# A change to a kernel

A Trainium2 kernel in raw Bass. Each change is traced through the code before it is run; then its result is given, and at the end why.

## The inputs

From the reference program:

~~~python
kernel_name = 'mk_decoder_postln_d4_seqx_r8_5ed7bc'
~~~

The reference program's inputs, by name, type and shape:

~~~text
x: float32 [16, 256, 128]
ctx_1024: float32 [16, 64, 128]
mask_BxS2_bk0: bool [16, 64]
mask_BxS_bk0: bool [16, 256]
mask_Bx1x1xS2_ff0: float32 [16, 1, 1, 64]
L0_attn_W_f: float32 [128, 128]
L0_attn_b_f: float32 [128]
L0_attn_W_i: float32 [128, 128]
L0_attn_b_i: float32 [128]
L0_attn_W_h: float32 [128, 128]
L0_attn_b_h: float32 [128]
L0_xattn_Wq: float32 [128, 128]
L0_xattn_Wkv: float32 [256, 128]
L0_xattn_Wout: float32 [128, 128]
L0_xattn_bout: float32 [128]
L0_ffn_clip_x: float32 [1]
L0_ffn_clip_down: float32 [1]
L0_ffn_w_gate: float32 [352, 128]
L0_ffn_w_up: float32 [352, 128]
L0_ffn_w_down: float32 [128, 352]
L1_attn_Wq: float32 [128, 128]
L1_attn_bq: float32 [128]
L1_attn_Wk: float32 [128, 128]
L1_attn_bk: float32 [128]
L1_attn_Wv: float32 [128, 128]
L1_attn_bv: float32 [128]
L1_attn_Wo: float32 [128, 128]
L1_attn_bo: float32 [128]
L1_xattn_Wq: float32 [128, 1024]
L1_xattn_Wkv: float32 [128, 2048]
L1_xattn_Wout: float32 [1024, 128]
L1_xattn_bout: float32 [128]
L1_ffn_gate_w: float32 [8, 128]
L1_ffn_ln_w: float32 [128]
L1_ffn_ln_b: float32 [128]
L1_ffn_fc1s: float32 [8, 512, 128]
L1_ffn_b1s: float32 [8, 512]
L1_ffn_fc2s: float32 [8, 128, 512]
L1_ffn_b2s: float32 [8, 128]
L2_attn_in_proj: float32 [128, 64]
L2_attn_out_proj: float32 [64, 128]
L2_attn_frequencies: float32 [64]
L2_attn_decays: float32 [64]
L2_attn_ss_W: float32 [128, 128]
L2_attn_ss_b: float32 [128]
L2_attn_gate_W: float32 [128, 128]
L2_attn_gate_b: float32 [128]
L2_attn_fin_W: float32 [128, 128]
L2_attn_fin_b: float32 [128]
L2_xattn_Wq: float32 [128, 128]
L2_xattn_bq: float32 [128]
L2_xattn_Wk: float32 [128, 128]
L2_xattn_bk: float32 [128]
L2_xattn_Wv: float32 [128, 128]
L2_xattn_bv: float32 [128]
L2_xattn_Wo: float32 [128, 128]
L2_xattn_bo: float32 [128]
L2_ffn_rhs: float32 [128, 128]
L3_attn_Wq: float32 [128, 128]
L3_attn_bq: float32 [128]
L3_attn_Wk: float32 [128, 128]
L3_attn_bk: float32 [128]
L3_attn_Wv: float32 [128, 256]
L3_attn_bv: float32 [256]
L3_attn_Wg: float32 [128, 256]
L3_attn_bg: float32 [256]
L3_attn_Wo: float32 [256, 128]
L3_attn_bo: float32 [128]
L3_xattn_cq_w: float32 [128, 128]
L3_xattn_cq_b: float32 [128]
L3_xattn_ck_w: float32 [128, 128]
L3_xattn_ck_b: float32 [128]
L3_xattn_cv_w: float32 [128, 128]
L3_xattn_cv_b: float32 [128]
L3_xattn_co_w: float32 [128, 128]
L3_xattn_co_b: float32 [128]
L3_xattn_co_g: float32 [128]
L3_xattn_co_be: float32 [128]
L3_xattn_sq_w: float32 [128, 128]
L3_xattn_sq_b: float32 [128]
L3_xattn_sk_w: float32 [128, 128]
L3_xattn_sk_b: float32 [128]
L3_xattn_sv_w: float32 [128, 128]
L3_xattn_sv_b: float32 [128]
L3_xattn_so_w: float32 [128, 128]
L3_xattn_so_b: float32 [128]
L3_xattn_so_g: float32 [128]
L3_xattn_so_be: float32 [128]
L3_xattn_fi_w: float32 [128, 512]
L3_xattn_fi_b: float32 [512]
L3_xattn_fo_w: float32 [512, 128]
L3_xattn_fo_b: float32 [128]
L3_xattn_fo_g: float32 [128]
L3_xattn_fo_be: float32 [128]
L3_ffn_w1_w: float32 [512, 128]
L3_ffn_w1_s: float32 [512]
L3_ffn_w2_w: float32 [512, 128]
L3_ffn_w2_s: float32 [512]
L3_ffn_h1_w: float32 [512, 512]
L3_ffn_h1_s: float32 [512]
L3_ffn_h2_w: float32 [512, 512]
L3_ffn_h2_s: float32 [512]
L3_ffn_w3_w: float32 [128, 512]
L3_ffn_w3_s: float32 [128]
~~~

## The kernel

This version passes the check below. Parts that the changes do not touch are left out, as marked.

~~~python
from contextlib import ExitStack
import numpy as np
import concourse.bass as bass
from concourse import mybir
ALU = mybir.AluOpType
ACT = mybir.ActivationFunctionType
AX = mybir.AxisListType.X
F32 = mybir.dt.float32
BF16 = mybir.dt.bfloat16
U32 = mybir.dt.uint32
I32 = mybir.dt.int32
U8 = mybir.dt.uint8
P = 128
B, S, D = 16, 256, 128
KV = 64
H, DK = 16, 8
TOK = B * S
G = 2
T = G * S
NT = T // P
ITERS = B // G
# ... lines 22 to 26 left out
class Signals:
    def __init__(self, ctx, nc, name, **steps):
        self.name, self.sem, self.place, self.total, self.next = name, {}, {}, {}, {}
        for engine, names in steps.items():
            names = names.split()
            self.sem[engine] = ctx.enter_context(nc.semaphore(f"{name}_{engine}"))
# ... lines 33 to 35 left out
    def up(self, engine, step):
        assert self.place[engine, step] == self.next[engine], (self.name, engine, step)
        self.next[engine] = (self.next[engine] + 1) % self.total[engine]
        return self.sem[engine], 1
    def done(self, engine, step, n):
        return self.sem[engine], n * self.total[engine] + self.place[engine, step] + 1
# ... lines 42 to 59 left out
COLUMNS = ["ss_b", "gate_b", "fin_b", "l2x_bq", "l2x_bk", "l2x_bv", "l2x_bo", "ret_bq", "ret_bk", "ret_bqs", "ret_bks", "ret_bg0", "ret_bg1", "ret_bo",
# ... lines 61 to 73 left out
CH = 3
QG = 2 * CH + 1
TINY = 1e-30
class WeightQuant:
    def __init__(self, ctx, nc, mem, natural, scales):
        self.mem, self.natural, self.scales = mem, natural, scales
        self.sig = Signals(ctx, nc, "weights", dve="max min max_d min_d amax scale inv norm norm_d magic whole",
                           pe="first second", act="copy0 copy1 copy2")
    def dve(self, dve):
        m, sg, nat, sc = self.mem, self.sig, self.natural, self.scales
# ... lines 84 to 104 left out
        m, sg = self.mem, self.sig
# ... lines 106 to 114 left out
        m, sg = self.mem, self.sig
# ... lines 116 to 122 left out
class GlobalScale:
    def __init__(self, ctx, nc, name, buf, clip):
        self.buf, self.clip = buf, clip
        self.sig = Signals(ctx, nc, name, dve="max min amax product scale inv", pool="all", act="sigmoid")
    def act(self, act):
        act.activation(self.buf[:, 3:4], self.clip, ACT.Sigmoid).then_inc(*self.sig.up("act", "sigmoid"))
    def pool(self, pool):
        b = self.buf
        pool.wait_ge(*self.sig.done("dve", "amax", 0))
        pool.partition_all_reduce(b[:, 2:3], b[:, 0:1], P, bass.bass_isa.ReduceOp.max)\
            .then_inc(*self.sig.up("pool", "all"))
    def dve(self, dve, source, negated=False):
        b, sg = self.buf, self.sig
        first, second = source if negated else (source, source)
# ... lines 137 to 155 left out
class QuantUp:
    def __init__(self, ctx, nc, mem, xscale, wscales):
        self.mem, self.xscale, self.wscales = mem, xscale, wscales
        self.setup = Signals(ctx, nc, "up_setup", dve="scales run negative")
        self.sig = Signals(ctx, nc, "up", pe="p0 p1 p2", act="s0 s1 s2 save",
                           dve="q1 q2 q3 u0 n0 u1 n1 u2 n2")
# ... lines 162 to 174 left out
        m, sg = self.mem, self.sig
# ... lines 176 to 192 left out
        m, sg = self.mem, self.sig
# ... lines 194 to 200 left out
        m, sg = self.mem, self.sig
# ... lines 202 to 208 left out
class QuantDown:
    def __init__(self, ctx, nc, mem, hscale, wscales):
        self.mem, self.hscale, self.wscales = mem, hscale, wscales
        self.setup = Signals(ctx, nc, "down_setup", dve="scale")
# ... lines 213 to 225 left out
FC = FF // P
class Choice:
    CHUNKS = 4
    def __init__(self, ctx, nc, mem, probs, tri, bits, iota, token, block):
# ... lines 230 to 249 left out
        bank = m.Z[:, 0:n]
# ... lines 251 to 263 left out
        for it in range(BITS):
# ... lines 265 to 281 left out
        before, total, scan, out = (x.rearrange("p (t e) -> p t e", e=EXPERTS) for x in work)
# ... lines 283 to 363 left out
        for it in range(BITS):
# ... lines 365 to 392 left out
class Experts:
    ROW = D + EXPERTS
    BUFFERS = 3
    def __init__(self, ctx, nc, mem, w1, b1, w2, b2, gain, shift, rows, total):
# ... lines 397 to 475 left out
    def act(self, act):
# ... lines 477 to 483 left out
        def gelu(e):
            if e >= 2:
                act.wait_ge(*rs.done("pe", "o", e - 2))
            for c in range(FC):
                act.wait_ge(*hd.done("pe", f"h{c}", e))
                act.activation(self.hidden(e, c), m.S[c // 2][:, c % 2, :], ACT.Gelu_apprx_tanh,
                               bias=self.b1[:, e * FC + c:e * FC + c + 1]).then_inc(*hd.up("act", f"g{c}"))
# ... lines 491 to 493 left out
    def dve(self, dve):
        m, tk, rs = self.mem, self.take, self.res
        def moments(e):
# ... lines 497 to 534 left out
PAD = P + S
class LongKernel:
    def __init__(self, ctx, nc, mem, w, stored):
        self.mem, self.w, self.stored = mem, w, stored
        self.sig = Signals(ctx, nc, "long_kernel", pe="k", act="decay rate env sin",
                           dve="freq arg turns turns2 r1 r2 r3 abs quarter modes prod zero k")
    def act(self, act):
        w, m, sg = self.w, self.mem, self.sig
# ... lines 543 to 549 left out
    def dve(self, dve):
        w, m, sg = self.w, self.mem, self.sig
        arg, turns = m.mode_arg[:, :], m.mode_turns[:, :]
# ... lines 553 to 575 left out
    def pe(self, pe):
        m, sg = self.mem, self.sig
        pe.wait_ge(*sg.done("dve", "prod", 0))
        pe.matmul(m.Z[:, 0:S], m.mode_prod[:, :], m.mode_arg[:, :], start=True, stop=True).then_inc(*sg.up("pe", "k"))
# ... lines 580 to 582 left out
CHUNK = 8
ROUNDS = D // CHUNK // 2
class Convolution:
    def __init__(self, ctx, nc, mem):
        self.mem = mem
        self.toeplitz = [ctx.enter_context(nc.semaphore(f"toeplitz{i}")) for i in range(2)]
        self.sig = Signals(ctx, nc, "conv", pe="c0 c1", act="out0_0 out0_1 out1_0 out1_1")
    def sync(self, sp, it, source, i):
        first = (it * 2 + i) * CHUNK * PAD
        rows = bass.AP(source.tensor, first + 1, [[1, P], [PAD, CHUNK], [1, S]])
        sp.dma_start(self.mem.toeplitz[i], rows).then_inc(self.toeplitz[i], 16)
    def pe(self, pe, it):
        m = self.mem
        x = m.x_tok.rearrange("p (b f d) -> p f d b", f=2, d=D)
        for i in range(2):
            pe.wait_ge(self.toeplitz[i], it * 16 + 16)
            out = m.S[i][:, 0, :]
            for ch in range(CHUNK):
                col = ch * B
# ... lines 602 to 609 left out
    def act(self, act, it):
        m = self.mem
        out = m.conv_tok.rearrange("p (b f d) -> p f d b", f=2, d=D)
        for i in range(2):
            act.wait_ge(*self.sig.done("pe", f"c{i}", it))
            for f in range(2):
                h = it * (2 * CHUNK) + i * CHUNK
                act.activation(out[:, f, bass.ds(h, CHUNK), :], m.S[i][:, 0, f * 128:f * 128 + CHUNK * B]
                               .rearrange("p (c b) -> p c b", b=B), ACT.Copy).then_inc(*self.sig.up("act", f"out{i}_{f}"))
SPARE = {0: 16, 1: 16, 2: 0, 3: 0}
SPARE_PAIR = {0: 16, 1: 17, 2: 0, 3: 1}
LAG = 3
def weave(ahead, behind, ticks, lag=LAG):
    for _ in range(lag):
        next(ahead)
    done, counts = object(), [lag, 0]
    live = [(1, behind), (0, ahead)]
    while live:
        for pair in list(live):
            if next(pair[1], done) is done:
                live.remove(pair)
            else:
# ... lines 632 to 637 stand in the diff
        self.sem = {engine: ctx.enter_context(nc.semaphore(f"{name}_{engine}")) for engine in engines}
        self.total, self.next = dict.fromkeys(engines, 0), dict.fromkeys(engines, 0)
class Section:
    def __init__(self, clock, **steps):
        self.clock, self.place = clock, {}
        for engine, names in steps.items():
            for step in names.split():
                self.place[engine, step] = clock.total[engine]
                clock.total[engine] += 1
    def up(self, engine, step):
        clock = self.clock
        assert self.place[engine, step] == clock.next[engine], (engine, step)
        clock.next[engine] = (clock.next[engine] + 1) % clock.total[engine]
        return clock.sem[engine], 1
    def done(self, engine, step, it):
        return self.clock.sem[engine], it * self.clock.total[engine] + self.place[engine, step] + 1
def each(count, *names):
    return " ".join(f"{name}{i}" for i in range(count) for name in names)
def idle(ticks):
    for _ in range(ticks):
        yield
# ... lines 659 to 664 left out
class LaneNorm:
    def __init__(self, clock, lane, biased=None):
        self.lane, self.biased = lane, biased
        self.sig = Section(clock, dve=tile_steps("stats", "aggr", "scaled"), pool="eps rstd", pe="first_features features",
                           act="first_out out" + " biased" * (biased is not None))
        self.halves = [("first_", slice(0, T // 2), range(0, NT // 2)), ("", slice(T // 2, T), range(NT // 2, NT))]
# ... lines 671 to 673 left out
        m, sg = self.lane, self.sig
# ... lines 675 to 688 left out
        m, sg = self.lane, self.sig
# ... lines 690 to 695 left out
        m, sg = self.lane, self.sig
        yield
        for (half, _, tiles), bank in zip(self.halves, (0, 1)):
# ... lines 699 to 704 left out
        m, sg = self.lane, self.sig
        out = m.xf[:, :] if out is None else out
        yield
        for (half, cols, _), bank in zip(self.halves, (0, 1)):
# ... lines 709 to 718 left out
class ExpertSum:
    def __init__(self, clock, lane):
        self.lane = lane
        self.sig = Section(clock, pool="xf", pe="z")
        self.loaded = clock.loaded
# ... lines 724 to 726 left out
    def pool(self, pool, x):
        pool.tensor_copy(self.lane.xf[:, :], x).then_inc(*self.sig.up("pool", "xf"))
        yield
    def pe(self, pe, n):
        m, sg = self.lane, self.sig
# ... lines 732 to 739 left out
    def z_ready(self, n):
        return self.sig.done("pe", "z", n)
class LaneReversal:
    def __init__(self, clock, lane, reverse):
        self.lane, self.reverse = lane, reverse
        self.sig = Section(clock, pe="turned", act="stored")
    def pe(self, pe, n, xs_ready):
        pe.wait_ge(*xs_ready)
        pe.matmul(self.lane.bank[:, 2, :], self.reverse, self.lane.xs[:, :, :].rearrange("p t d -> p (t d)"), start=True, stop=True)\
          .then_inc(*self.sig.up("pe", "turned"))
        yield
    def act(self, act, n, tokens):
        act.wait_ge(*self.sig.done("pe", "turned", n))
        act.activation(tokens, self.lane.bank[:, 2, :], ACT.Copy).then_inc(*self.sig.up("act", "stored"))
        yield
# ... lines 755 to 772 stand in the diff
            mm = pe.matmul(m.bank[:, 0, :], m.whole[0:r, QG + c, :], m.whole_h[0:r, c, :], start=(c == 0), stop=(c == CH - 1))
        mm.then_inc(*sg.up("pe", "product"))
# ... lines 775 to 792 stand in the diff
                                      "dil_part0_", "dil_part1_", "dil_part2_", "dil_part3_"))
    def local_keys(self, b, g):
        return self.lane.segkeys[:, b * SEGS + g, :]
    def peaks(self, pe, step):
        m = self.lane
        for p in range(2):
# ... lines 799 to 805 stand in the diff
        pe.matmul(bank[:, 0, :], w["q"], m.xf[:, :], start=True, stop=True).then_inc(*sg.up("pe", "q"))
        pe.matmul(bank[:, 1, :], w["k"], m.xf[:, :], start=True, stop=True).then_inc(*sg.up("pe", "k"))
# ... lines 808 to 817 left out
        mm.then_inc(*sg.up("pe", "vd"))
        yield
        for b in range(G):
            if b:
                pe.wait_ge(*sg.done("dve", f"norm{b - 1}", n))
            else:
                pe.wait_ge(*sg.done("act", "v1", n))
                pe.wait_ge(*sg.done("dve", f"vd{G - 1}", n))
# ... lines 826 to 865 left out
        for b in range(G):
# ... lines 867 to 888 left out
            pe.wait_ge(*sg.done("act", f"dil_exp{b}", n))
# ... lines 890 to 897 left out
            for i in range(2):
                out = bank[:, 0, i * P:(i + 1) * P]
                pe.matmul(out, m.heads[:, 2 * b + i, :], m.ident, start=True, stop=False)
                for g in range(SEGS):
# ... lines 902 to 908 stand in the diff
        m, sg = self.lane, self.sig
        bank = m.bank
        wide = bank[:, :, :].rearrange("p r c -> p (r c)")
        act.wait_ge(*sg.done("pe", "q", n))
        act.activation(m.qf[:, :], bank[:, 0, :], ACT.Identity, bias=self.bq).then_inc(*sg.up("act", "q"))
        act.wait_ge(*sg.done("pe", "v", n))
        for j in range(2):
# ... lines 916 to 921 stand in the diff
            act.wait_ge(*sg.done("pe", f"turned{b}", n))
            act.activation(m.weights, wide, ACT.Exp, scale=DK ** -0.5).then_inc(*sg.up("act", f"exp{b}"))
            yield
            act.wait_ge(*sg.done("pe", f"out{b}", n))
            act.activation(m.outT, bank[:, 0, :], ACT.Copy).then_inc(*sg.up("act", f"copied{b}"))
            yield from idle(2)
        for b in range(G):
            yield from idle(2)
            act.wait_ge(*sg.done("pe", f"dil_turned{b}", n))
            act.activation(m.weights, wide, ACT.Exp, scale=DK ** -0.5).then_inc(*sg.up("act", f"dil_exp{b}"))
            yield from idle(2)
            act.wait_ge(*sg.done("pe", f"dil_sum{b}", n))
            for i, (name, segs) in enumerate((("end", slice(0, SEGS, SEGS - 1)), ("middle", slice(1, SEGS - 1)))):
                act.activation(m.af[:, b * S:(b + 1) * S].rearrange("p (g k) -> p g k", k=SEG)[:, segs, :],
                               bank[:, 0, 0:S].rearrange("p (g k) -> p g k", k=SEG)[:, segs, :],
                               ACT.Identity, bias=self.bv2[:, i:i + 1]).then_inc(*sg.up("act", f"{name}{b}"))
# ... lines 938 to 944 left out
    def dve(self, dve, n):
        m, sg = self.lane, self.sig
        bank = m.bank
# ... lines 948 to 984 left out
        for b in range(G):
# ... lines 986 to 1001 left out
            dve.tensor_tensor(m.dil_recip, m.dil_recip, self.neighbours, ALU.mult).then_inc(*sg.up("dve", f"dil_weight{b}"))
            dve.wait_ge(*sg.done("dve", f"dil_weight{b}", n))
            for r in range(4):
                out = m.parts[:, r // 2, :, r % 2 * 64:(r % 2 + 1) * 64].rearrange("p g (h e) -> p h g e", e=DK)
                dve.tensor_tensor(out, sums[:, r, :, 0:DK].rearrange("p (h g) e -> p h g e", g=SEGS),
                                  recip[:, r, :].rearrange("p (h g) -> p h g", g=SEGS).unsqueeze(3).broadcast_to([P, 8, SEGS, DK]),
                                  ALU.mult).then_inc(*sg.up("dve", f"dil_part{r}_{b}"))
            yield from idle(2)
    TICKS = 1 + 10 * G
    def z_ready(self, n):
        return self.sig.done("pe", "z", n)
class LaneWide:
    def __init__(self, clock, lane, w, bias):
        self.lane, self.w, self.bias = lane, w, bias
# ... lines 1016 to 1047 stand in the diff
        pe.wait_ge(*sg.done("pool", "ctx", n))
        for kind, at, first in (("k", 0, 0), ("v", PAIRS * P, 2)):
            for half in range(2):
                pe.wait_ge(*sg.done("act" if half == 0 else "dve", f"q{4 + first + half}", n))
# ... lines 1052 to 1057 left out
        for b in range(G):
            if b == 0:
                pe.wait_ge(*sg.done("act", "v1", n))
# ... lines 1061 to 1088 left out
        for u in range(NT):
# ... lines 1090 to 1105 left out
            mm.then_inc(*sg.up("pe", f"out{u}"))
            if u + 2 < NT:
# ... lines 1108 to 1118 stand in the diff
            if p % 4 == 2:
                yield
# ... lines 1121 to 1130 left out
        def exp(u):
            act.wait_ge(*sg.done("dve", f"sub{u}", n))
            act.activation(m.prob[u % 2], m.prob[u % 2], ACT.Exp, scale=self.scale).then_inc(*sg.up("act", f"exp{u}"))
# ... lines 1134 to 1145 left out
        m, sg = self.lane, self.sig
        bank = m.bank
# ... lines 1148 to 1191 left out
    def z_ready(self, n):
        return self.sig.done("pe", f"out{NT - 1}", n)
class LaneGate:
    def __init__(self, clock, lane, w):
        self.lane, self.w = lane, w
        self.sig = Section(clock, pe="logits", dve="max sub sum recip prob", act="exp", pool="gates save")
# ... lines 1198 to 1207 left out
    def act(self, act, n):
        m, sg = self.lane, self.sig
        act.wait_ge(*sg.done("dve", "sub", n))
        act.activation(m.gate[:, :], m.gate[:, :], ACT.Exp).then_inc(*sg.up("act", "exp"))
        yield
    def dve(self, dve, n):
        m, sg = self.lane, self.sig
# ... lines 1215 to 1228 left out
        m, sg = self.lane, self.sig
# ... lines 1230 to 1236 left out
class GatedConvolution:
    def __init__(self, clock, lane, w, cols):
        self.lane, self.w, self.cols = lane, w, cols
        self.sig = Section(clock, pool="conv", pe="tokens gate ss z", act="af gate ss biased", dve="product")
    def pool(self, pool, n, conv):
        m, sg = self.lane, self.sig
        pool.tensor_copy(m.heads[:, :, :].rearrange("p t d -> p (t d)"), conv).then_inc(*sg.up("pool", "conv"))
        yield
    def pe(self, pe, n, x_ready):
        m, sg, w = self.lane, self.sig, self.w
# ... lines 1247 to 1259 left out
        m, sg = self.lane, self.sig
# ... lines 1261 to 1267 left out
    def dve(self, dve, n):
        m, sg = self.lane, self.sig
        yield
        dve.wait_ge(*sg.done("act", "ss", n))
        dve.tensor_tensor(m.work[2], m.work[0], m.work[1], ALU.mult).then_inc(*sg.up("dve", "product"))
    def z_ready(self, n):
        return self.sig.done("pe", "z", n)
class LaneCross:
    TICKS = 5 * G + 2
    def __init__(self, clock, lane):
        self.lane = lane
        self.sig = Section(clock, pool="blank", pe="q k v " + each(G, "scores", "peaks", "turned", "out", "back") + " z_tokens z",
                           act="q " + each(G, "exp", "copied") + " af",
                           dve="keys0 keys1 keys2 keys3 " + each(G, "v") + " "
                               + each(G, "max0_", "max1_", "query0_", "query1_", "recip", "norm"))
    def pe(self, pe, n, w, x_ready, ctx_ready, biased_ready, mask=False):
        m, sg = self.lane, self.sig
        bank = m.bank
# ... lines 1286 to 1346 left out
    def act(self, act, n, bq, bv, mask=False):
        m, sg = self.lane, self.sig
# ... lines 1349 to 1367 left out
    def pool(self, pool, n, free):
        m = self.lane
        pool.wait_ge(*free)
        m.carry(pool)
        pool.memset(m.peaks_all, 0.0).then_inc(*self.sig.up("pool", "blank"))
        yield from idle(self.TICKS)
    def dve(self, dve, n, key_bias):
        m, sg = self.lane, self.sig
        bank = m.bank
# ... lines 1377 to 1412 left out
    def z_ready(self, n):
        return self.sig.done("pe", "z", n)
class LaneRecurrent:
    TICKS = 4
    def __init__(self, clock, lane, w, cols):
        self.lane, self.w, self.cols = lane, w, cols
        self.sig = Section(clock, pe="f i h z", act="abs_f abs_i exp_f exp_i log_f log_i gate_f gate_i sig_h",
                           dve="min_f min_i sp_f sp_i diff min_h g u input " + each(G, "scan"))
    def pe(self, pe, n, x_ready):
        m, sg = self.lane, self.sig
# ... lines 1423 to 1430 left out
        m, sg = self.lane, self.sig
# ... lines 1432 to 1449 left out
        m, sg = self.lane, self.sig
# ... lines 1451 to 1478 left out
    def z_ready(self, n):
        return self.sig.done("pe", "z", n)
class TokenQuant:
    def __init__(self, clock, lane, row):
        self.lane, self.row = lane, row
        self.sig = Section(clock, pe="x product z", act="x",
                           dve="max min amax scale inv norm magic whole " + tile_steps("tok"))
    def dve(self, dve, n, xs_ready):
        m, sg, q = self.lane, self.sig, self.lane.token_scale
# ... lines 1488 to 1512 left out
        m, sg = self.lane, self.sig
# ... lines 1514 to 1532 left out
    def act(self, act, n):
        m, sg = self.lane, self.sig
        act.wait_ge(*sg.done("pe", "x", n))
        act.activation(m.whole_x[:, :], m.bank[:, 0, :], ACT.Copy).then_inc(*sg.up("act", "x"))
        yield from idle(2)
    def z_ready(self, n):
        return self.sig.done("pe", "z", n)
HV = 2 * DK
class Retention:
    TICKS = 2 + 3 * NT + 1
    def __init__(self, clock, lane, w, cols, v_bias):
        self.lane, self.w, self.cols, self.v_bias = lane, w, cols, v_bias
# ... lines 1545 to 1551 left out
        self.sig = Section(clock, pe="q qs k ks v g kt state " + each(NT, "scores", "out", "back") + " turned z",
                           act="v0 v1 g0 g1 kt" + act + f" root{last}", pool="v0 v1",
                           dve="cos_q sin_q q cos_k sin_k k " + tile_steps("masked_q") + " state" + dve
                               + f" var{last} total{last} recip{last} norm{last} c0 c1")
    def pe(self, pe, n, x_ready, biased_ready):
        m, sg, w = self.lane, self.sig, self.w
        bank = m.bank
# ... lines 1559 to 1623 left out
        m, sg = self.lane, self.sig
        bank = m.bank
# ... lines 1626 to 1653 left out
    def pool(self, pool, n):
        m, sg = self.lane, self.sig
        bias = self.v_bias.rearrange("p (h e) -> p h e", e=HV).unsqueeze(1).broadcast_to([P, 2, H, HV])
# ... lines 1657 to 1663 left out
        m, sg = self.lane, self.sig
# ... lines 1665 to 1741 left out
    def z_ready(self, n):
        return self.sig.done("pe", "z", n)
class SelfLayer:
    ORDER = [(b, j) for b in range(G) for j in (0, 2, 1, 3)]
    TICKS = 1 + 5 * len(ORDER) + 1
    def __init__(self, clock, lane, w, cols):
        self.lane, self.w, self.cols = lane, w, cols
        units = len(self.ORDER)
        self.sig = Section(clock, pe="k q v " + each(units, "scores", "row", "turned", "out", "back") + " z_tokens z",
                           act="k q v " + each(units, "exp", "copied") + " af", pool="blank",
                           dve="keys0 keys2 keys1 keys3 " + each(units, "max", "query", "recip", "norm"))
# ... lines 1753 to 1866 left out
    def z_ready(self, n):
        return self.sig.done("pe", "z", n)
class FeedForward:
    def __init__(self, clock, lane, w1, b1, w2):
        self.lane, self.w1, self.b1, self.w2 = lane, w1, b1, w2
        self.sig = Section(clock, pe="h0 h1 h2 h3 z", act="g0 g1 g2 g3")
# ... lines 1873 to 1889 left out
    def z_ready(self, n):
        return self.sig.done("pe", "z", n)
class SumLayer:
    def __init__(self, clock, lane):
        self.lane = lane
        self.sig = Section(clock, pe="z")
    def pe(self, pe, n, x_ready, xo_ready):
        m = self.lane
        pe.wait_ge(*x_ready)
        pe.wait_ge(*xo_ready)
        summed(pe, m.bank[:, 3, :], ((m.xf, m.ident), (m.xo, m.ident))).then_inc(*self.sig.up("pe", "z"))
    def z_ready(self, n):
        return self.sig.done("pe", "z", n)
class TernaryLayer:
    TICKS = 6
    def __init__(self, clock, lane, w, scale):
        self.lane, self.w, self.scale = lane, w, scale
        self.sig = Section(clock, pe="up0 up1 up2 up3 a0 a1 a2 a3 b0 b1 b2 b3 z",
                           act="silu0 silu1 silu2 silu3 a0 a1 a2 a3 b0 b1 b2 b3", dve="up0 up1 up2 up3")
# ... lines 1909 to 1961 left out
    def z_ready(self, n):
        return self.sig.done("pe", "z", n)
class Memory:
    pass
def decoder(nc, dram, out):
    with ExitStack() as ctx:
        m = Memory()
        def sb(name, shape, dt=F32):
            return ctx.enter_context(nc.sbuf_tensor(name, shape, dt))
        def sem(name):
            return ctx.enter_context(nc.semaphore(name))
# ... lines 1973 to 1982 left out
        col = {name: cols[:, i:i + 1] for i, name in enumerate(COLUMNS)}
# ... lines 1984 to 1997 left out
        weights = sb("weights", [P, 4, 1024])
        turned_out, smalls = sb("outT", [P, 512]), sb("smalls", [P, 256])
# ... lines 2000 to 2035 left out
        bv2 = sb("bv2", [P, 2])
# ... lines 2037 to 2085 left out
        def carry(pool):
            turn[0] = (turn[0] + 1) % 8
            pool.tensor_tensor(m.carrier["pool"][:, turn[0]:turn[0] + 1], m.eps4[:, 0:1], m.eps4[:, 0:1], ALU.add)
# ... lines 2089 to 2160 left out
        near, far = Memory(), Memory()
        for i, lane in enumerate((near, far)):
            lane.bank, lane.ident, lane.half2, lane.eps4, lane.minus_half = m.banks[i], m.ident, m.half2, m.eps4, m.minus_half
            lane.carry, lane.carry_product, lane.whole, lane.whole_h, lane.downscale = carry, carry_product, m.whole, m.whole_h, m.downscale[:, 0:1]
# ... lines 2165 to 2171 stand in the diff
        near.query, near.outT = spread[:, 2048:2560].rearrange("p (a q) -> p a q", a=2), spread[:, 2560:3072]
        near.parts = spread[:, 2048:3072].rearrange("p (i g d) -> p i g d", i=2, g=SEGS)
        near.peaks_all = spread[:, 3072:3584]
        near.peaks = near.peaks_all.rearrange("p (a i c) -> p a i c", a=2, i=2)
        near.dilvals = packs["wC"][:, 0:G * 8 * LaneSegment.BLOCK].rearrange("p (b c) -> p b c", b=G)
# ... lines 2177 to 2182 stand in the diff
        far.moments, far.rstd = smalls[:, 220:228].rearrange("p (t s) -> p t s", t=NT), smalls[:, 228:232]
        far.smax, far.rsum, far.carrier = smalls[:, 164:180], smalls[:, 180:196], smalls[:, 232:233]
        far.prob, far.probT = [weights[:, 2 + i, :] for i in range(2)], [spread[:, 3584:4096], m.states[:, :]]
        far.wide_q, far.wide_o = m.wide_q, m.wide_o
        far.wide_k = m.gates[:, 0:4, :].rearrange("p a t -> p (a t)").rearrange("p (c b j k) -> p c b j k", b=G, j=2, k=KV)
        far.wide_v = m.gates[:, 4:6, :].rearrange("p a (c k) -> p (a c) k", k=P)
        far.ctxd = m.ctxd[:, :, :, :].rearrange("p b i k -> p (b i k)")[:, 0:G * KV]
# ... lines 2190 to 2195 stand in the diff
        for lane in lanes:
            lane.reteps, lane.retvar, lane.retrstd = halves(lane, 64, H), halves(lane, 96, H), halves(lane, 128, H)
# ... lines 2198 to 2204 left out
        masks_loaded = sem("masks_loaded")
# ... lines 2206 to 2208 left out
        hscale = GlobalScale(ctx, nc, "hscale", hbuf, col["clip_h"])
# ... lines 2210 to 2244 left out
        def lane_pool(pool, i, it):
            g, lane = part[i], lanes[i]
            at = bass.ds(it * 2 * T + i * T, T)
            words = bass.ds(it * 2 * G * KV + i * G * KV, G * KV)
# ... lines 2249 to 2276 left out
        def lane_pe(pe, i, it):
# ... lines 2278 to 2280 left out
            def biased(k):
# ... lines 2282 to 2338 left out
        first = []
# ... lines 2340 to 2347 left out
        def first_pool(pool, i, it):
            g, lane = first[i], starts[i]
            words = bass.ds(it * 2 * G * KV + i * G * KV, G * KV)
# ... lines 2351 to 2375 left out
        def first_dve(dve, i, it):
            g = first[i]
            yield from g.recurrent.dve(dve, it)
            yield from idle(i * LAG)
# ... lines 2380 to 2432 stand in the diff
            yield from far_wide.dve(dve, it)
# ... lines 2434 to 2445 stand in the diff
            g, clock = Memory(), Clock(ctx, nc, f"end{i}")
            ends.append(g)
            clock.loaded = sem(f"end{i}_loaded")
            g.sum, g.norm, g.turn = ExpertSum(clock, lane), LaneNorm(clock, lane), LaneReversal(clock, lane, w["reverse"])
# ... lines 2450 to 2464 left out
        def end_dve(dve, i, it):
            yield
# ... lines 2467 to 2473 stand in the diff
        @block.sync
        def _(sp):
            sp.dma_start(packs["wA"][:, :], dram["wA"]).then_inc(loaded["wA"], 16)
            sp.dma_start(packs["wX"], dram["wX"]).then_inc(loaded["wX"], 16)
            sp.dma_start(m.x_all[:, :], dram["xT"]).then_inc(loaded["x"], 16)
            sp.dma_start(cols[:, :], dram["cols"]).then_inc(loaded["cols"], 16)
            sp.dma_start(mode_pack, dram["modes"]).then_inc(loaded["modes"], 16)
            sp.dma_start(m.ctx_all[:, :], dram["ctxT"]).then_inc(loaded["ctx"], 16)
# ... lines 2482 to 2484 left out
            for g in first:
                sp.wait_ge(*g.norm[1].sig.done("act", "out", ITERS // 2 - 1))
            sp.dma_start(packs["wY"], dram["wY"]).then_inc(saved, 16)
            def load_masks(it):
                source = dram["masks"].tensor
                sp.dma_start(far.mask_raw[:, 0:T], bass.AP(source, it * T, [[TOK + CTX, 1], [1, T]])).then_inc(masks_loaded, 16)
                sp.dma_start(far.mask_raw[:, T:], bass.AP(source, it * G * KV + TOK, [[TOK + CTX, 1], [1, G * KV]]))\
                  .then_inc(masks_loaded, 16)
            def store_rows(it):
                sp.wait_ge(*far_norm.sig.done("dve", f"scaled{NT - 1}", it))
# ... lines 2495 to 2531 left out
            for g in part:
                sp.wait_ge(*g.norm[NG - 1].sig.done("act", "out", ITERS // 2 - 1))
            sp.dma_start(out, m.x_all[:, :]).then_inc(stored, 16)
            sp.wait_ge(stored, 16)
        @block.gpsimd
        def _(pool):
            pool.memset(m.minus_half[:, :], -0.5).then_inc(*const.up("pool", "minus_half"))
            pool.memset(m.eps4[:, :], EPS).then_inc(*const.up("pool", "eps4"))
            pool.wait_ge(*const.done("pool", "eps4", 0))
# ... lines 2541 to 2548 left out
            pool.memset(far.qmask, 1.0).then_inc(*const.up("pool", "qones"))
            pool.memset(far.kmask, -far.big).then_inc(*const.up("pool", "kones"))
            for g in range(G * SEGS):
# ... lines 2552 to 2558 stand in the diff
                weave(end_pool(pool, 0, it), end_pool(pool, 1, it), end_ticks, 1)
            pool.wait_ge(*conv.sig.done("act", "out1_1", ROUNDS - 1))
# ... lines 2561 to 2566 left out
        def _(pe):
# ... lines 2568 to 2572 left out
            for g in first:
                pe.wait_ge(*g.norm[1].sig.done("act", "out", ITERS // 2 - 1))
            quant.pe(pe)
# ... lines 2576 to 2582 stand in the diff
            experts.pe(pe)
            with pe.Fori(0, ITERS // 2) as it:
                weave(end_pe(pe, 0, it), end_pe(pe, 1, it), end_ticks, 1)
            for g in ends:
                pe.wait_ge(*g.turn.sig.done("act", "stored", ITERS // 2 - 1))
# ... lines 2588 to 2597 left out
        def _(act):
# ... lines 2599 to 2604 left out
            xscale.act(act)
            hscale.act(act)
            act.wait_ge(*up.setup.done("dve", "negative", 0))
# ... lines 2608 to 2614 stand in the diff
            with act.Fori(0, ROUNDS) as it:
                conv.act(act, it)
            act.wait_ge(loaded["wG"], 16)
# ... lines 2618 to 2620 left out
        def _(dve):
# ... lines 2622 to 2639 left out
            dve.tensor_scalar(bv2[:, 1:2], col["l1_bv"], 1.75, None, ALU.mult).then_inc(*const.up("dve", "bv_mid"))
            quant.dve(dve)
            for g in first:
                dve.wait_ge(*g.norm[1].sig.done("act", "out", ITERS // 2 - 1))
# ... lines 2644 to 2647 left out
            dve.wait_ge(*up.sig.done("dve", "n2", ITERS - 1))
            hscale.dve(dve, (m.hmax[:, 0:CH], m.hmax[:, CH:]), negated=True)
            down.dve_setup(dve)
            dve.wait_ge(*up.sig.done("act", "save", ITERS - 1))
            dve.wait_ge(*const.done("pool", f"seg{G * SEGS - 1}", 0))
            dve.wait_ge(saved, 16)
            dve.memset(near.peaks_all, 0.0).then_inc(*const.up("dve", "peaks"))
# ... lines 2655 to 2658 left out
                                     op0=ALU.mult, op1=ALU.subtract).then_inc(*const.up("dve", "dil_bias"))
            for b in range(G):
# ... lines 2661 to 2667 stand in the diff
            experts.dve(dve)
            with dve.Fori(0, ITERS // 2) as it:
                weave(end_dve(dve, 0, it), end_dve(dve, 1, it), end_ticks, 1)
# ... lines 2671 to 2678 left out
            for before, part, step, rest in (("mask", mask_parts[0], "high", "rest"),
# ... lines 2680 to 2683 left out
                if rest:
                    dve.wait_ge(*ready_g.done("dve", step, 0))
                    dve.tensor_tensor(m.ctxmask, m.ctxmask, part, ALU.subtract).then_inc(*ready_g.up("dve", rest))
# ... lines 2687 to 2820 left out
~~~

## The check

Each version is built for the chip and then run in the instruction-level simulator with its race detector on. The run must end, and the outputs must be finite and agree with the reference within bounds. A version can fail by a data race, a semaphore race, a deadlock, NaN or inf, wrong values, a read of memory that it has not written, or a refusal by the build. The simulator fills memory that was never written with NaN and refuses most reads of bytes that still belong to an earlier tile.

## Change 1, to the kernel above

~~~diff
--- before.py
+++ after.py
@@ -632,6 +632,14 @@
                 counts[pair[0]] += 1
     ticks.append(tuple(counts))
     assert len(set(ticks)) == 1, ticks
+MIDDLE = "nfnfnfnfnfnfnfnfnfnffnfnfnnffnnfnfnfnfnfnffnfnfn"
+MIDDLE_ALONE = "nnnnf" * 6
+def turns(near, far, order):
+    for who in order:
+        next(near if who == "n" else far, None)
+    for rest in (near, far):
+        for _ in rest:
+            pass
 class Clock:
     def __init__(self, ctx, nc, name):
         engines = ("pe", "act", "dve", "pool")
@@ -755,18 +763,22 @@
 class LaneDown:
     def __init__(self, clock, lane, hscale):
         self.lane, self.hscale = lane, hscale
-        self.sig = Section(clock, dve="q1 q2 q3 resid", pe="product z")
+        self.sig = Section(clock, pool="x", dve="q1 q2 q3 resid", pe="product z")
+    def pool(self, pool, n, x):
+        pool.tensor_copy(self.lane.sum, x).then_inc(*self.sig.up("pool", "x"))
+        yield from idle(3)
     def dve(self, dve, n, h):
         m, sg = self.lane, self.sig
         quantise(dve, sg, n, h, m.quant_work, m.whole_h[:, :, :], self.hscale.buf[:, 5:6])
         yield
+        dve.wait_ge(*sg.done("pool", "x", n))
         dve.wait_ge(*sg.done("pe", "product", n))
-        dve.scalar_tensor_tensor(out=m.resid[:, :], in0=m.bank[:, 0, :], scalar=m.downscale, in1=m.xf[:, :],
+        dve.scalar_tensor_tensor(out=m.sum, in0=m.bank[:, 0, :], scalar=m.downscale, in1=m.sum,
                                  op0=ALU.mult, op1=ALU.add).then_inc(*sg.up("dve", "resid"))
-        yield
-    def pe(self, pe, n, x_ready):
-        m, sg = self.lane, self.sig
-        pe.wait_ge(*x_ready)
+        yield from idle(2)
+    def pe(self, pe, n):
+        m, sg = self.lane, self.sig
+        yield
         pe.wait_ge(*sg.done("dve", "q3", n))
         for c in range(CH):
             r = min(P, INNER - c * P)
@@ -775,18 +787,18 @@
         yield
         pe.wait_ge(*sg.done("dve", "resid", n))
         for i in range(NT):
-            mm = pe.transpose(m.bank[:, 3, i * P:(i + 1) * P], m.resid[:, i * P:(i + 1) * P], m.ident)
+            mm = pe.transpose(m.bank[:, 3, i * P:(i + 1) * P], m.sum[:, i * P:(i + 1) * P], m.ident)
         mm.then_inc(*sg.up("pe", "z"))
         yield
     def z_ready(self, n):
         return self.sig.done("pe", "z", n)
 class LaneSegment:
     BLOCK = 2 * SEGS * (DK + 1)
-    def __init__(self, clock, lane, w, bq, bv2, neighbours):
-        self.lane, self.w, self.bq, self.bv2, self.neighbours = lane, w, bq, bv2, neighbours
+    def __init__(self, clock, lane, w, bq, bv2, bo, neighbours):
+        self.lane, self.w, self.bq, self.bv2, self.bo, self.neighbours = lane, w, bq, bv2, bo, neighbours
         self.sig = Section(clock, pe="q k v vd " + each(G, "scores", "peaks", "turned", "out", "back") + " "
                                      + each(G, "dil_scores", "dil_peaks", "dil_turned", "dil_out", "dil_sum") + " z",
-                           act="q v0 v1 " + each(G, "exp", "copied") + " " + each(G, "dil_exp", "end", "middle"),
+                           act="q v0 v1 biased " + each(G, "exp", "copied") + " " + each(G, "dil_exp", "end", "middle"),
                            dve="keys0 keys1 keys2 keys3 dil0 dil1 dil2 dil3 vd0 vd1 "
                                + each(G, "max0_", "max1_", "query0_", "query1_", "recip", "norm") + " "
                                + each(G, "dil_max0_", "dil_max1_", "dil_query0_", "dil_query1_", "dil_recip", "dil_weight",
@@ -799,7 +811,7 @@
             for i in range(2):
                 mm = pe.transpose(m.bank[:, 0, (2 * p + i) * P:(2 * p + i + 1) * P], m.peaks[:, p, i, :], m.ident)
         mm.then_inc(*self.sig.up("pe", step))
-    def pe(self, pe, n, x_ready, biased_ready):
+    def pe(self, pe, n, x_ready):
         m, sg, w = self.lane, self.sig, self.w
         bank = m.bank
         pe.wait_ge(*x_ready)
@@ -902,7 +914,6 @@
                     mm = pe.matmul(out, m.parts[:, i, g, :], m.ident, start=False, stop=(g == SEGS - 1))
             mm.then_inc(*sg.up("pe", f"dil_sum{b}"))
             yield
-        pe.wait_ge(*biased_ready)
         pe.wait_ge(*sg.done("act", f"middle{G - 1}", n))
         summed(pe, bank[:, 3, :], ((m.resid, m.ident), (m.af, w["o"]))).then_inc(*sg.up("pe", "z"))
     def act(self, act, n):
@@ -916,6 +927,7 @@
             rows = slice(SEG * j, SEG * j + SEG)
             act.activation(m.segvals[rows, :, :].rearrange("p g (c j e) -> p g c j e", j=2, e=9)[:, :, :, j, 0:8],
                            bank[rows, 2, :].rearrange("p (g c e) -> p g c e", c=8, e=8), ACT.Copy).then_inc(*sg.up("act", f"v{j}"))
+        act.activation(m.resid[:, :], m.xf[:, :], ACT.Identity, bias=self.bo).then_inc(*sg.up("act", "biased"))
         yield
         for b in range(G):
             yield from idle(2)
@@ -1016,32 +1028,29 @@
         self.scale = (2 * KV // 2) ** -0.5
         units = " ".join(f"max{u} sub{u} sum{u} recip{u} mul{u}" for u in range(NT))
         order = "max0 sub0 " + " ".join(f"sum{u} recip{u} mul{u}" + (f" max{u + 1} sub{u + 1}" if u + 1 < NT else "") for u in range(NT))
-        self.sig = Section(clock, pool="xf ctx qmask kmask",
+        self.sig = Section(clock, pool="ctx qmask kmask",
                            pe="q0 q1 q2 q3 q4 q5 q6 q7 k0 k1 v0 v1 w0 w1 scores0 scores1 "
                               + " ".join(f"first{u} second{u} out{u}" + (f" scores{u + 2}" if u + 2 < NT else "") for u in range(NT)),
                            act="biased q0 q2 q4 q6 v0 v1 w00 w01 exp0 "
                                + " ".join(f"copy0_{u} copy1_{u}" + (f" exp{u + 1}" if u + 1 < NT else "") for u in range(NT)),
                            dve="q1 q3 q5 q7 k00 k01 k10 k11 w10 w11 " + order)
     TICKS = 5 + 2 * NT + 1
-    def pool(self, pool, n, x, x_ready, words, mask_words, mask_ready):
-        m, sg = self.lane, self.sig
-        pool.wait_ge(*x_ready)
-        m.carry(pool)
-        pool.tensor_copy(m.xf[:, :], x).then_inc(*sg.up("pool", "xf"))
+    def pool(self, pool, n, words, mask_words, mask_ready):
+        m, sg = self.lane, self.sig
         pool.tensor_copy(m.ctxd, words).then_inc(*sg.up("pool", "ctx"))
         pool.wait_ge(*mask_ready)
         m.carry(pool)
         pool.tensor_copy(m.qmask[0:1, :], mask_words[:, 0:T]).then_inc(*sg.up("pool", "qmask"))
         pool.tensor_scalar(m.kmask[0:1, :], mask_words[:, T:], m.big, None, ALU.mult).then_inc(*sg.up("pool", "kmask"))
         yield from idle(self.TICKS)
-    def pe(self, pe, n):
+    def pe(self, pe, n, x_ready):
         m, sg, w = self.lane, self.sig, self.w
         bank = m.bank
-        pe.wait_ge(*sg.done("pool", "xf", n))
+        pe.wait_ge(*x_ready)
         for p in range(PAIRS):
             if p >= 4:
                 pe.wait_ge(*sg.done("act" if p % 2 == 0 else "dve", f"q{p - 4}", n))
-            pe.matmul(bank[:, p % 4, :], w["q"][:, p * P:(p + 1) * P], m.xf[:, :], start=True, stop=True)\
+            pe.matmul(bank[:, p % 4, :], w["q"][:, p * P:(p + 1) * P], m.x, start=True, stop=True)\
               .then_inc(*sg.up("pe", f"q{p}"))
             if p % 4 == 3:
                 yield
@@ -1108,11 +1117,11 @@
                 pe.wait_ge(*sg.done("dve", f"sub{u + 1}", n))
                 scores(u + 2)
             yield
-    def act(self, act, n):
+    def act(self, act, n, x_ready):
         m, sg = self.lane, self.sig
         bank = m.bank
-        act.wait_ge(*sg.done("pool", "xf", n))
-        act.activation(m.resid[:, :], m.xf[:, :], ACT.Identity, bias=self.bias).then_inc(*sg.up("act", "biased"))
+        act.wait_ge(*x_ready)
+        act.activation(m.resid[:, :], m.x, ACT.Identity, bias=self.bias).then_inc(*sg.up("act", "biased"))
         for p in range(0, PAIRS, 2):
             act.wait_ge(*sg.done("pe", f"q{p}", n))
             act.activation(m.wide_q[:, p, :], bank[:, p % 4, :], ACT.Copy).then_inc(*sg.up("act", f"q{p}"))
@@ -2165,7 +2174,6 @@
         near.xf, near.xs, near.resid, near.qf, near.af, near.heads = m.xf, m.xs, m.resid, m.qf, m.af, m.heads
         near.stats, near.moments, near.rstd, near.carrier = m.stats, m.moments, m.rstd[:, :], smalls[:, 162:163]
         near.weights = weights[:, 0:2, :].rearrange("p a c -> p (a c)")
-        near.quant_work = near.weights[:, 0:CH * T].rearrange("p (c t) -> p c t", t=T)
         near.segkeys = m.keys[:, :, :].rearrange("p b c -> p (b c)").rearrange("p (g c) -> p g c", g=G * SEGS)
         near.segflat, near.segvals = m.segflat, m.segflat[:, 0:G * SEGS * 144].rearrange("p (g c) -> p g c", c=144)
         near.dilkeys = spread[:, 1536:2048].rearrange("p (b c) -> p b c", b=G)
@@ -2177,6 +2185,7 @@
         near.small, near.dil_recip = smalls[:, 0:32], smalls[:, 32:160]
         near.head4, near.pair2, near.dil_pair2, near.mask8 = w["head4y"], w["pair2y"], w["pair2_dil"], w["mask8"]
         near.local_bias, near.dil_bias = biases[:, 0:4], biases[:, 4:].rearrange("p (j g k) -> p j g k", j=4, k=NEAR)
+        near.xn = far.x = m.big[:, 1, 0:T]
         far.xf, xs, far.resid = (spread[:, i * T:(i + 1) * T] for i in range(3))
         far.xs = xs.rearrange("p (t d) -> p t d", d=P)
         far.stats = smalls[:, 196:220].rearrange("p (t s) -> p t s", t=NT)
@@ -2190,6 +2199,12 @@
         spare_vals = m.vals[:, :, :].rearrange("p b c -> p (b c)")
         far.mask_raw, far.qmask, far.kmask = spare_vals[0:1, 0:160].bitcast(U8), spare_vals[0:2, 160:416].bitcast(BF16), m.kmask_g[:, :]
         far.gate, far.gsmall, far.big = m.gate, m.gsmall, 2.0 ** 100
+        lead = Memory()
+        lead.bank, lead.ident, lead.eps4, lead.minus_half, lead.carry = far.bank, m.ident, m.eps4, m.minus_half, carry
+        lead.whole, lead.whole_h, lead.downscale, lead.sum = m.whole, m.whole_h, m.downscale[:, 0:1], turned_out[:, :]
+        lead.quant_work = weights[:, 2:4, :].rearrange("p a c -> p (a c)")[:, 0:CH * T].rearrange("p (c t) -> p c t", t=T)
+        lead.xf, lead.xs = near.xf, m.big[:, 0, 0:T].rearrange("p (t d) -> p t d", d=P)
+        lead.stats, lead.moments, lead.rstd, lead.carrier = far.stats, far.moments, far.rstd, far.carrier
         def halves(lane, start, width, source=None):
             source = lane.smalls if source is None else source
             return lambda i: source[:, start + i % 2 * width:start + (i % 2 + 1) * width]
@@ -2380,53 +2395,67 @@
             yield from g.norm[0].dve(dve, it, g.recurrent.z_ready(it))
             yield from g.cross.dve(dve, it, start_bias)
             yield from g.norm[1].dve(dve, it, g.cross.z_ready(it))
+        clock = Clock(ctx, nc, "lead")
+        lead_down = LaneDown(clock, lead, hscale)
+        lead_norm = LaneNorm(clock, lead)
         clock = Clock(ctx, nc, "near")
-        near_group = Section(clock, pool="xf")
-        near_down = LaneDown(clock, near, hscale)
-        near_norm = [LaneNorm(clock, near, col["l1_bo"])]
-        near_segment = LaneSegment(clock, near, {k: w[f"l1_w{k}"] for k in "qkvo"}, col["l1_bq"], bv2, w["neighbours"])
-        near_norm.append(LaneNorm(clock, near))
+        near_segment = LaneSegment(clock, near, {k: w[f"l1_w{k}"] for k in "qkvo"}, col["l1_bq"], bv2, col["l1_bo"], w["neighbours"])
+        near_norm = LaneNorm(clock, near)
         clock = Clock(ctx, nc, "far")
         far_wide = LaneWide(clock, far, {"q": w["l1x_wq"], "kv": w["l1x_wkv"], "o": w["l1x_wo"]}, col["l1x_bo"])
         far_norm = LaneNorm(clock, far)
         far_gate = LaneGate(clock, far, w["gate_w"])
+        def later(it, first=1):
+            return not isinstance(it, int) or it >= first
+        def lead_pool(pool, it):
+            if later(it):
+                pool.wait_ge(*lead_norm.sig.done("dve", f"stats{NT - 1}", it - 1))
+            yield from lead_down.pool(pool, it, group(m.x_all, it))
+            yield from lead_norm.pool(pool, it)
+        def lead_pe(pe, it):
+            if later(it, 2):
+                pe.wait_ge(*far_norm.sig.done("act", "out", it - 2))
+            yield from lead_down.pe(pe, it)
+            yield from lead_norm.pe(pe, it)
+        def lead_act(act, it):
+            yield from idle(3)
+            if later(it, 1):
+                act.wait_ge(*near_segment.sig.done("pe", "vd", it - 1))
+                act.wait_ge(*near_segment.sig.done("act", "biased", it - 1))
+            yield from lead_norm.act(act, it)
+        def lead_dve(dve, it):
+            yield from lead_down.dve(dve, it, m.big[:, :, bass.ds(it * T, T)])
+            yield from lead_norm.dve(dve, it, lead_down.z_ready(it))
         def near_pool(pool, it):
-            if not isinstance(it, int):
-                pool.wait_ge(*far_wide.sig.done("pool", "xf", it - 1))
-                m.carry(pool)
-            pool.tensor_copy(near.xf[:, :], group(m.x_all, it)).then_inc(*near_group.up("pool", "xf"))
-            yield from idle(2)
-            yield from near_norm[0].pool(pool, it)
             yield from idle(LaneSegment.TICKS)
-            yield from near_norm[1].pool(pool, it)
+            yield from near_norm.pool(pool, it)
         def near_pe(pe, it):
-            first = near_norm[0].sig
-            yield from near_down.pe(pe, it, near_group.done("pool", "xf", it))
-            yield from near_norm[0].pe(pe, it)
-            yield from near_segment.pe(pe, it, first.done("act", "out", it), first.done("act", "biased", it))
-            yield from near_norm[1].pe(pe, it)
+            if later(it):
+                pe.wait_ge(*near_norm.sig.done("act", "out", it - 1))
+            yield from near_segment.pe(pe, it, lead_norm.sig.done("act", "out", it))
+            yield from near_norm.pe(pe, it)
         def near_act(act, it):
-            yield from idle(2)
-            yield from near_norm[0].act(act, it)
             yield from near_segment.act(act, it)
-            yield from near_norm[1].act(act, it)
+            if later(it):
+                act.wait_ge(*far_wide.sig.done("pe", "q7", it - 1))
+                act.wait_ge(*far_wide.sig.done("act", "biased", it - 1))
+            yield from near_norm.act(act, it, out=near.xn)
         def near_dve(dve, it):
-            yield from near_down.dve(dve, it, m.big[:, :, bass.ds(it * T, T)])
-            yield from near_norm[0].dve(dve, it, near_down.z_ready(it))
             yield from near_segment.dve(dve, it)
-            yield from near_norm[1].dve(dve, it, near_segment.z_ready(it))
+            yield from near_norm.dve(dve, it, near_segment.z_ready(it))
         def far_pool(pool, it):
-            yield from far_wide.pool(pool, it, near.xf[:, :], near_norm[1].sig.done("act", "out", it),
-                                     m.ctx_all[:, bass.ds(it * G * KV, G * KV)], far.mask_raw, (masks_loaded, it * 32 + 32))
+            yield from far_wide.pool(pool, it, m.ctx_all[:, bass.ds(it * G * KV, G * KV)], far.mask_raw, (masks_loaded, it * 32 + 32))
             yield from far_norm.pool(pool, it)
             yield from far_gate.pool(pool, it, far_norm.sig.done("act", "out", it), group(m.x_all, it),
                                      gates_all[:, bass.ds(it * NT * EXPERTS, NT * EXPERTS)])
         def far_pe(pe, it):
-            yield from far_wide.pe(pe, it)
+            if isinstance(it, int) and it == ITERS - 1:
+                pe.wait_ge(*far_gate.sig.done("dve", "sub", it - 1))
+            yield from far_wide.pe(pe, it, near_norm.sig.done("act", "out", it))
             yield from far_norm.pe(pe, it)
             yield from far_gate.pe(pe, it, far_norm.sig.done("act", "out", it))
         def far_act(act, it):
-            yield from far_wide.act(act, it)
+            yield from far_wide.act(act, it, near_norm.sig.done("act", "out", it))
             yield from far_norm.act(act, it)
             yield from far_gate.act(act, it)
         def far_dve(dve, it):
@@ -2434,12 +2463,18 @@
             dve.wait_ge(saved, it * 48 + 16)
             yield from far_norm.dve(dve, it, far_wide.z_ready(it))
             yield from far_gate.dve(dve, it)
-        def near_and_far(engine, ahead, behind):
-            for _ in ahead(engine, 0):
+        def both(first, second):
+            yield from first
+            yield
+            yield from second
+        def middle(engine, lead, near, far):
+            for _ in lead(engine, 0):
                 pass
-            with engine.Fori(1, ITERS) as it:
-                weave(ahead(engine, it), behind(engine, it - 1), middle_ticks, 0)
-            for _ in behind(engine, ITERS - 1):
+            turns(near(engine, 0), lead(engine, 1), MIDDLE_ALONE)
+            with engine.Fori(1, ITERS - 1) as it:
+                turns(near(engine, it), both(far(engine, it - 1), lead(engine, it + 1)), MIDDLE)
+            turns(near(engine, ITERS - 1), far(engine, ITERS - 2), MIDDLE)
+            for _ in far(engine, ITERS - 1):
                 pass
         ends = []
         for i, lane in enumerate(lanes):
@@ -2467,7 +2502,7 @@
             yield from ends[i].norm.dve(dve, it, ends[i].sum.z_ready(it))
             dve.wait_ge(*ends[i].turn.sig.done("pe", "turned", it))
             yield
-        ticks, end_ticks, first_ticks, middle_ticks = [], [], [], []
+        ticks, end_ticks, first_ticks = [], [], []
         def group(buffer, it):
             return buffer[:, bass.ds(it * T, T)]
         block = ctx.enter_context(nc.Block())
@@ -2552,7 +2587,7 @@
                 pool.tensor_copy(near.segvals[:, g, :].rearrange("p (c j e) -> p c j e", j=2, e=9)[:, :, :, 8],
                                  m.half2.unsqueeze(1).broadcast_to([P, 8, 2])).then_inc(*const.up("pool", f"seg{g}"))
             pool.wait_ge(*const.done("pool", f"seg{G * SEGS - 1}", 0))
-            near_and_far(pool, near_pool, far_pool)
+            middle(pool, lead_pool, near_pool, far_pool)
             experts.pool(pool, choice.rank.done("dve", "slots", 0), (saved, 16 + 48 * ITERS))
             pool.wait_ge(experts.added, 16 * NT * EXPERTS)
             with pool.Fori(0, ITERS // 2) as it:
@@ -2576,7 +2611,7 @@
             pe.wait_ge(*quant.sig.done("act", "copy2", 0))
             with pe.Fori(0, ITERS) as it:
                 up.pe(pe, it)
-            near_and_far(pe, near_pe, far_pe)
+            middle(pe, lead_pe, near_pe, far_pe)
             choice.pe(pe)
             pe.wait_ge(loaded["wE"], 16)
             pe.wait_ge(loaded["b2"], 16)
@@ -2608,7 +2643,7 @@
             with act.Fori(0, ITERS) as it:
                 up.act(act, it, m.big[:, :, bass.ds(it * T, T)])
             act.wait_ge(*const.done("pool", f"seg{G * SEGS - 1}", 0))
-            near_and_far(act, near_act, far_act)
+            middle(act, lead_act, near_act, far_act)
             experts.act(act)
             with act.Fori(0, ITERS // 2) as it:
                 weave(end_act(act, 0, it), end_act(act, 1, it), end_ticks, 1)
@@ -2661,7 +2696,7 @@
                 dve.tensor_copy(near.dilvals[:, b, :].rearrange("p (c g e) -> p c g e", g=2 * SEGS, e=DK + 1)[:, :, :, DK],
                                 w["mask8"].unsqueeze(1).broadcast_to([P, 8, 2 * SEGS])).then_inc(*const.up("dve", f"dil_ones{b}"))
             dve.wait_ge(*const.done("dve", "dil_ones1", 0))
-            near_and_far(dve, near_dve, far_dve)
+            middle(dve, lead_dve, near_dve, far_dve)
             dve.wait_ge(loaded["wD"], 16)
             dve.wait_ge(*far_gate.sig.done("pool", "save", ITERS - 1))
             choice.dve(dve)
~~~

### Trace

1. Hunks in order.
 - `turns`, `MIDDLE` and `MIDDLE_ALONE` are added as fixed issue orders.
 - `LaneDown` gains a pool step `x` and accumulates in `m.sum`, with three yields per engine.
 - `LaneSegment` forms `resid` on ScalarE (new step `biased`).
 - `LaneWide` drops pool `xf` and reads `m.x`.
 - Aliases: `near.xn = far.x = m.big[:, 1, 0:T]`. `lead` has the far bank, far stats and rstd, `turned_out` as `sum`, `weights[:, 2:4]` as `quant_work`, `big[:, 0, 0:T]` as `xs` and `near.xf` as `xf`.
 - Clocks are `lead`, `near` and `far`. Driver `middle` replaces `near_and_far` on pool, pe, act and dve.

2. Schedule, with ITERS = 16/2 = 8. It starts with lead(0), then near(0) with lead(1) in the order `"nnnnf" * 6`. The loop runs it = 1..6 with near(it), far(it-1), lead(it+1). Then come near(7) with far(6), and last far(7). Lead covers 0..7, near 0..7 and far 0..7, each once.

3. Do the place assertions hold? The lead clock has pool `x eps rstd`, dve `q1 q2 q3 resid` then norm steps, and pe `product z` then features. `lead_pool`, `lead_dve` and `lead_pe` issue in that order. In near act, `biased` is declared after `v1` and issued after the loop over j. Far pool starts `ctx qmask kmask`, matching the code. No printed line still names `near_group` or pool `xf` of the wide layer. The counts close.

4. Does the tick alignment produce a deadlock? Lead head: pool `idle(3)`; act `idle(3)`; dve one yield plus `idle(2)`; pe one at entry, one after product, one after z. All are 3. Near loses the same prefix on every engine, and wide yields are unchanged. `turns` advances all engines by the same string and drains leftovers near first on each. Waits then point to the same or an earlier stage, except the cross waits below.
 Lead act(it+1) waits near `vd` of it, a product of near's opening ticks, while `both` puts the whole far generator before it. In the prologue four near ticks precede each lead tick. `near_act` waits far `q7` and `biased` of it-1 only after 21 segment ticks, with far's opening ticks already interleaved. `q7` itself waits only for near out(it-1) and far's own copies. There is no cycle.

5. Who protects the far bank between lead and far? For lead(1), `later(1, 2)` is false, so no wait in `lead_pe` names lead out(0) to stop `product` from overwriting bank 0 while ScalarE reads it. Is that a PSUM collision? TensorE's order first takes four near steps, and near's first is `pe.wait_ge(*x_ready)` with `lead_norm.sig.done("act", "out", 0)`. TensorE has passed that wait before issuing product(1), so this closes.

6. Loop trip it = 1: far_pe(0) writes banks 0..3 after lead(1). `MIDDLE` begins with `n`, so near_pe(1) waits lead out(1) before far's first matmul. A middle trip, it = 4, waits lead out(4) before far(3). Lead(5) then waits far_norm out(3) through `it - 2`. The gate's bank reads are on VectorE before lead's `q3`, and `pe.wait_ge(*sg.done("dve", "q3", n))` covers them. On the tail, far(7) follows far(6) with no lead between, and `pe.wait_ge(*far_gate.sig.done("dve", "sub", it - 1))` supplies the missing order.

7. Is `near.xf` overwritten while near still reads it? Readers are the q, k, v and vd matmuls and the `biased` activation. Lead act(it) waits near `vd` and `biased` of it-1 before `lead_norm.act`. TensorE matmuls complete in program order, as the Trainium skill states under TensorE, so vd covers q, k and v. Near's q(it) waits lead out(it). Both directions close.

8. Is `far.x` safe? Near act out(it) writes it after far `q7` and `biased` of it-1, the last readers of `m.x`. Far pe and act wait near out(it). On trip 0 the bytes `big[:, 1, 0:512]` are also h of group 0. Near out(0) follows lead out(0), which follows features, scaled, z and `resid` of lead(0). VectorE waits product(0) before resid, and product waits q3, so h(0) has been read. Later groups start at it*512 and do not overlap.

9. `lead.xs` at `big[:, 0, 0:512]` is written by lead scaled(0) after that same quantise. Scaled(it+1) waits z(it+1), which TensorE issues after features(it), so the transposes have read. The full declaration of `m.big` is left out, so its dtype cannot be settled here; both channel chunks used have all 128 partitions (only chunk 2 is partial).

10. `sum`: pool copy(it) waits lead stats3(it-1), which follow z(it-1), so the transposes and the in-place sum are finished. DVE waits pool `x` and pe `product` before reading. At it = 0 the copy has no new wait. Its x_all read already depended on the first layers' completion. Other uses of `turned_out` lie in omitted lines. The bank is the only PSUM operand of the sum, and GpSimd touches only SBUF. The copy follows a dynamic wait without `m.carry`; the body of that device is printed, but its need is not, and no printed line makes it a sync requirement.

11. `quant_work` needs 3*512 = 1536 of 2048 columns in `far.prob`. Lead quantise comes after far_norm dve, which waits the final wide output, so probT transposes are done. Far(it) rewrites prob on VectorE later, after its own resid wait. `whole_h` is rewritten only after product(it-1) was waited. Shared stats, moments and rstd: far scaled waited pool `rstd`, so pool's reads ended before lead's stats.

12. The removed pool copy to far.xf also held back far_norm out(it) against pool save(it-1). Now pool `ctx`(it) is issued after save(it-1), pe waits `ctx` before k and v, and out(it) follows. The Trainium skill warns that Pool cores may run ahead of each other, but completion needs all eight. A core finishes its share of save before its share of ctx, so ctx completion covers the earlier reads. The old ctxd readers finished before far_norm.pool(it-1) passed its waits.

13. Near `resid`: z waits act `middle1`, whose count exceeds that of `biased`, so the dropped `biased_ready` wait is covered. Rewriting resid at it+1 follows near out(it), hence z(it). Near bank reuse is covered by the wait on near out(it-1) in `near_pe`.

14. Weighing: every new alias has a closing wait. The riskiest is TensorE's lead product(1) into far bank 0 against ScalarE's out(0), closed by near's `pe.wait_ge(*x_ready)` ahead of it in the fixed order. Residual doubt lies in omitted declarations (`m.big`, the norm's lane fields) and in the omitted uses of `turned_out`. The forecast is a pass.

Verdict before the run: it passes the check (chance of passing: 78 in 100).

### Result

The version passed the check. It also gave the right result on a Trainium2 chip.

## Why change 1 passed

A near version failed with a data race:

~~~text
PsumBankConflict: PSUM bank conflict (core 0): PE WRITE(banks0) and the earlier Activation READ(banks0) both use PSUM bank 0, partitions 0-31, and nothing orders them: the earlier instruction is Activation instruction #220 and engine PE is only synchronized with Activation instructions through #219.
Prior Instruction I-6165 : ACT Activation wait:S[near_pe]>=26 out=[dt.float32@big_set+4096:[[12288, 128], [1, 256]]] in=[dt.float32@banks0_set:[[2048, 128], [1, 256]], 0, 1, 0] func=ActivationFunctionType.Copy  update:S[near_act]++1
[cut]
~~~

From that version to this one:

~~~diff
--- before.py
+++ after.py
@@ -633,5 +633,5 @@
     ticks.append(tuple(counts))
     assert len(set(ticks)) == 1, ticks
-MIDDLE = "nf" * 24
+MIDDLE = "nfnfnfnfnfnfnfnfnfnffnfnfnnffnnfnfnfnfnfnffnfnfn"
 MIDDLE_ALONE = "nnnnf" * 6
 def turns(near, far, order):
@@ -2406,13 +2406,19 @@
         far_norm = LaneNorm(clock, far)
         far_gate = LaneGate(clock, far, w["gate_w"])
+        def later(it, first=1):
+            return not isinstance(it, int) or it >= first
         def lead_pool(pool, it):
+            if later(it):
+                pool.wait_ge(*lead_norm.sig.done("dve", f"stats{NT - 1}", it - 1))
             yield from lead_down.pool(pool, it, group(m.x_all, it))
             yield from lead_norm.pool(pool, it)
         def lead_pe(pe, it):
+            if later(it, 2):
+                pe.wait_ge(*far_norm.sig.done("act", "out", it - 2))
             yield from lead_down.pe(pe, it)
             yield from lead_norm.pe(pe, it)
         def lead_act(act, it):
             yield from idle(3)
-            if not isinstance(it, int):
+            if later(it, 1):
                 act.wait_ge(*near_segment.sig.done("pe", "vd", it - 1))
                 act.wait_ge(*near_segment.sig.done("act", "biased", it - 1))
@@ -2425,9 +2431,11 @@
             yield from near_norm.pool(pool, it)
         def near_pe(pe, it):
+            if later(it):
+                pe.wait_ge(*near_norm.sig.done("act", "out", it - 1))
             yield from near_segment.pe(pe, it, lead_norm.sig.done("act", "out", it))
             yield from near_norm.pe(pe, it)
         def near_act(act, it):
             yield from near_segment.act(act, it)
-            if not isinstance(it, int) or it:
+            if later(it):
                 act.wait_ge(*far_wide.sig.done("pe", "q7", it - 1))
                 act.wait_ge(*far_wide.sig.done("act", "biased", it - 1))
@@ -2442,4 +2450,6 @@
                                      gates_all[:, bass.ds(it * NT * EXPERTS, NT * EXPERTS)])
         def far_pe(pe, it):
+            if isinstance(it, int) and it == ITERS - 1:
+                pe.wait_ge(*far_gate.sig.done("dve", "sub", it - 1))
             yield from far_wide.pe(pe, it, near_norm.sig.done("act", "out", it))
             yield from far_norm.pe(pe, it)
~~~

The easiest break was near bank 0, between group 0's final norm output on ScalarE and group 1's first matmul. The near version's message names the read. `S[near_pe]>=26` is `first_features` of trip 0: 4 steps q k v vd, 10 local, 10 dilated, z, then number 26. The output starts at `big_set+4096` and is 256 wide, so it is the first half of `near.xn`. The message does not name the PE write; it is likely `pe.matmul(bank[:, 0, :], w["q"], m.xf[:, :]` of trip 1.

That matmul's own `x_ready` is lead's `out`, another clock's activation. It did not cover the near read: PE was synchronized only through #219, and the read is #220. In the kernel before the change, near's pool copy waited for `far_wide` `xf` of it-1, which had waited for near's `out` of it-1, and PE waited for that copy. The change removed this chain.

`pe.wait_ge(*near_norm.sig.done("act", "out", it - 1))` restores it. `out` follows `first_out` on the same semaphore, so the wait covers both halves. The rule comes from the message and a skill page: two engines touching one PSUM bank in the same quadrant must be ordered. This version also passed on the chip.

The trace in hindsight. Step 13 decided it: "Near bank reuse is covered by the wait on near out(it-1) in `near_pe`". It is one line, with no trip run by hand. Step 14 ranked lead `product`(1) against `out`(0) in the far bank as riskiest, while the access that broke in the near version was in near's bank 0. The message settles step 9's dtype doubt: `big_set` is float32 with rows of 12288. Steps 9, 10 and 11 lean on left-out lines (partial chunk, other uses of `turned_out`, norm internals). Step 4's "There is no cycle" was not counted through the whole string; the clean run settles it for this version.

To carry over. When a change splits a pipeline into separately clocked stages and removes a copy whose wait chain also released a PSUM bank, check that the stage's first matmul of the next trip waits for the last activation that read its own bank. A wait on another stage's output may not cover it.
